# A change to a kernel

A Trainium2 kernel in raw Bass for eight cores. Each change is traced through the code before it is run; then its result is given, and at the end why.

## The kernel

This version passes the check below. Parts that the changes do not touch are left out, as marked.

~~~python
import numpy as np
import concourse.bass as bass
import concourse.mybir as mybir
from concourse.bass_utils import run_bass_kernel_spmd
from contextlib import ExitStack
F32 = mybir.dt.float32
BF16 = mybir.dt.bfloat16
I32 = mybir.dt.int32
ALU = mybir.AluOpType
ACT = mybir.ActivationFunctionType
AX = mybir.AxisListType
NCORES = 8
B_ALL, T, D = 32, 64, 128
B = B_ALL // NCORES
TOK = B * T
LN_EPS, HEAD_EPS = 1e-5, 1e-6
GE = "sem-ge"
MAGIC = 1.5 * 2.0 ** 23
BIG = 1e30
SPLIT = T // 2
# ... lines 21 to 23 left out
NB = B * SPLIT
E, HID = 8, 256
KH = HID // 128
FF, RANK = 512, 32
FB = FF // 128
R, DR = 16, 8
GRP = T // 4
NH, DH = 4, 32
HEADS, HD, NK = 16, 8, 5
HH = HEADS // 2
PTS = HEADS * NK
PAIRS = B // 2
def spread(ap, axis, n):
    shape = list(ap.shape)
    return ap.unsqueeze(axis).broadcast_to(shape[:axis] + [n] + shape[axis:])
def cut(i, n):
    return slice(i * n, i * n + n)
# ... lines 41 to 62 left out
def build(nc, w, mask, out):
    ctx = ExitStack()
    with ctx:
        def sb(name, shape, dt=F32):
            return ctx.enter_context(nc.sbuf_tensor(name, shape, dt))
        def sem(name):
            return ctx.enter_context(nc.semaphore(name))
        ps = ctx.enter_context(nc.psum_tensor("ps", [128, 8, 512], F32))
        v, loaded = {}, {}
        tiles = {}
        for pack, parts in PACKS.items():
            tiles[pack] = sb("pack_" + pack, [128, sum(c for _, _, c in parts)])
            loaded[pack] = sem("loaded_" + pack)
# ... lines 76 to 80 left out
        mask_loaded = sem("mask_loaded")
        out_stored = sem("out_stored")
# ... lines 83 to 87 left out
        cT = v["cT"]
        ident = v["ident"]
# ... lines 90 to 98 stand in the diff
            counts["v"] += 1
            ins.then_inc(v_step, 1)
        def end(ins):
# ... lines 102 to 108 left out
        LNB = 3
        ln_q, ln_r = sb("ln_q", [128, TOK]), sb("ln_r", [128, TOK])
# ... lines 111 to 120 stand in the diff
            yield h + 1
            nc.scalar.activation(ln_r[:, 0:cols], ps[:, LNB, 256:256 + cols], ACT.Sqrt, bias=eps[:, :]).wait_op(ln_var, n + 1, GE).then_inc(ln_std, 1)
        def ln_vector(dve, n, cols, dst):
            begin(nc.vector.reciprocal(ln_r[:, 0:cols], ln_r[:, 0:cols]).wait_op(ln_std, n + 1, GE))
# ... lines 125 to 128 left out
            end(nc.vector.tensor_tensor(dst, c, r, ALU.mult)).then_inc(ln_done, 1)
        def drain(work):
            for _ in work:
                pass
        HAT = NK * HH * T
# ... lines 134 to 153 left out
        STEPS = 4 * 4
# ... lines 155 to 162 left out
        (a1_proj_ready, a1_proj_copied, a1_scored, a1_vt_ready, a1_v_copied, a1_max_ready, a1_shifted, a1_exp_ready, a1_rcp_ready,
         a1_prob_ready, a1_turned, a1_pt_copied, a1_attended, a1_o_copied, a1_out_ready, a1_sum_ready) = [sem("a1_" + s) for s in (
             "proj_ready", "proj_copied", "scored", "vt_ready", "v_copied", "max_ready", "shifted", "exp_ready", "rcp_ready",
             "prob_ready", "turned", "pt_copied", "attended", "o_copied", "out_ready", "sum_ready")]
        v8_zeroed, a1_rest_ready, a1_rest_copied = sem("v8_zeroed"), sem("a1_rest_ready"), sem("a1_rest_copied")
        def a1_project_rows(bank, m, rows, t0, t1):
            src = xn if m == A1_Q else cT
# ... lines 170 to 247 left out
        def a1_values(dve, h):
            if h >= 1:
                dve.wait_ge(a1_attended, h)
            for r in range(2):
                half = slice(64 * r, 64 * r + 64)
                src = ps[half, A1_VT, 0:256].rearrange("p (g j d) -> p j g d", g=2, j=4)[:, :, :, 0:DR]
# ... lines 254 to 258 left out
        def a1_add(dve, part):
            r = ROUNDS[part]
            y = ps[:, A1_OUT, 0:64 * len(r)].rearrange("p (h j x) -> p j h x", j=B, x=STEPS)
            xs = x.rearrange("p (j h x) -> p j h x", j=B, x=STEPS)[:, :, r.start:r.stop, :]
            dve.wait_ge(a1_out_ready, part + 1)
            for j in range(B):
                ins = nc.vector.scalar_tensor_tensor(xs[:, j], y[:, j], v["bo"], xs[:, j], ALU.add, ALU.add)
# ... lines 266 to 277 left out
        def a1_copy_attended(act, h):
            act.wait_ge(a1_attended, h + 1)
            for g in range(4):
                for r in range(2):
                    src = ps[32 * r:32 * r + 32, A1_AV, :].rearrange("p (n k g t) -> p n k g t", n=8, k=4, g=4)[:, :, :, g, :]
# ... lines 283 to 311 left out
        def f2_vector(dve, at, part):
# ... lines 313 to 320 left out
            xs = x_bt[:, :, t0:t1]
            nc.vector.scalar_tensor_tensor(xs, ps[:, 3, 256:256 + n].rearrange("p (b t) -> p b t", b=B), v["b2"], xs, ALU.add,
                                           ALU.add).wait_op(f2_out_ready, part + 1, GE).then_inc(x_done, 1)
        def f2_scalar(act, at, part):
# ... lines 325 to 328 left out
            for k in range(FB):
                nc.scalar.activation(f2_h[:, k, 0:n], ps[:, 3 + k, 0:n], ACT.Gelu_apprx_tanh,
                                     bias=v["b1"][:, k:k + 1]).wait_op(f2_h_ready, FB * part + k + 1, GE).then_inc(f2_gelu_ready, 1)
# ... lines 332 to 497 left out
            nc.tensor.matmul(ps[:, SC, L_TOTAL:L_TOTAL + 1], v["mean"], l_pone[:, :], start=True, stop=True)
# ... lines 499 to 516 left out
        def l_fill(count):
            for _ in range(count):
                nc.tensor.matmul(ps[:, SC, 128:128 + FILL], l_fill16[:, 0:128], l_fill16[:, 0:FILL], start=True, stop=True)
# ... lines 520 to 564 left out
        def l_step_vector(dve, t, meanwhile):
# ... lines 566 to 568 left out
            begin(nc.vector.transpose(l_ot[:, :], l_tt[:, 3, :]).wait_op(l_o_ready, t + 1, GE))
# ... lines 570 to 579 left out
            nc.vector.scalar_tensor_tensor(l_y[:, :], ctxt[t % 2], l_rcp[:, :], l_hp[:, :], ALU.mult, ALU.add).wait_op(l_ctx_ready, t + 1, GE).then_inc(l_y_ready, 1)
            nc.vector.transpose(l_yt[:, :], l_y[:, :]).wait_op(l_y_ready, t + 1, GE).then_inc(l_yt_ready, 1)
            meanwhile(3 * t + 2)
        def l_step_scalar(act, t, meanwhile):
# ... lines 584 to 587 left out
            nc.scalar.activation(l_p[:, :], score, ACT.Exp, bias=l_nmax[:, :], accum_out=l_sum[:, :]).wait_op(l_max_ready, t + 1, GE).then_inc(l_exp_ready, 1)
            meanwhile(3 * t + 1)
            nc.scalar.activation(l_attn[:, t, :], l_yt[:, 0:B], ACT.Tanh).wait_op(l_yt_ready, t + 1, GE).then_inc(l_attn_ready, 1)
            meanwhile(3 * t + 2)
        GATE_BANK, UP_BANK, MIX_OUT = (4, 5), 6, 7
# ... lines 593 to 601 left out
        (mx_routed, mx_weights, mx_turned, mx_wrow_ready, mx_spread, mx_xw_ready, mx_gate_ready, mx_up_ready, mx_tanh_ready, mx_product, mx_hid_ready,
         mx_down, mx_picked) = [sem("mx_" + s) for s in ("routed", "weights", "turned", "wrow_ready", "spread", "xw_ready", "gate_ready", "up_ready", "tanh_ready",
                                                         "product", "hid_ready", "down", "picked")]
        ROUTE = 4
        LN_MIX8 = ln_index(2, 0)
        ITEMS = [E] + list(range(E))
# ... lines 608 to 610 left out
        m_shifted, m_exp_ready = sem("m_shifted"), sem("m_exp_ready")
        def mx_picks_gpsimd(pool):
            pick3 = mx_pick[PICK_PARTS]
            pstep(pool, nc.gpsimd.tensor_copy(mx_ident[:, :], ident))
            nc.gpsimd.tensor_copy(mx_pick[1][:, :, :], spread(ident[0:E, 0:E], 2, 128)).then_inc(mx_picked, 1)
            rows = PICK_PARTS * E
            pstep(pool, nc.gpsimd.tensor_copy(pick3[:, :, :], spread(ident[0:rows, 0:E], 2, 128)))
            for part in range(1, PICK_PARTS):
                pstep(pool, nc.gpsimd.tensor_tensor(pick3[:, :, :], pick3[:, :, :], spread(ident[0:rows, cut(part, E)], 2, 128), ALU.add))
            nc.gpsimd.engine_nop().then_inc(mx_picked, 1)
        def mx_sizes(c, second):
            if second:
# ... lines 623 to 633 stand in the diff
            s = "2" if second else "1"
            have(pe, "moe" + s)
            pe.wait_ge(mx_picked, 2)
            nln = LN_MIX8 if second else ln_index(c, 0)
            pe.wait_ge(ln_done, nln + 1)
            for i in range(tiles_):
                mm = nc.tensor.matmul(ps[0:size, LNB, cut(i, E)], mx_xn[:, cut(i, size)], v["router" + s], start=True, stop=True)
            mm.then_inc(mx_routed, 1)
            def weight(kind, e, k):
                if e == E:
# ... lines 644 to 649 stand in the diff
                                          start=True, stop=True)
# ... lines 651 to 656 stand in the diff
                nc.tensor.matmul(ps[:, spread_bank[e % ahead], 0:cols], mx_pick[parts][:, e, :], mx_wrow[0:parts * E, 0:cols],
                                 start=True, stop=True).then_inc(mx_spread, 1)
            def down(i):
                e = ITEMS[i]
# ... lines 661 to 693 left out
                    down(i - 1)
            yield q + len(ITEMS) + 1
# ... lines 696 to 702 stand in the diff
            have(dve, "moe" + s)
            nln = LN_MIX8 if second else ln_index(c, 0)
            dve.wait_ge(ln_done, nln + 1)
# ... lines 706 to 714 left out
            def product(i):
# ... lines 716 to 721 left out
                nc.vector.tensor_tensor(mx_hid[i % 2][:, 0:KH * cols], th, ps[:, up_bank[i % ahead], 0:KH * cols], ALU.mult).wait_op(mx_up_ready, 9 * n + i + 1, GE).then_inc(mx_hid_ready, 1)
# ... lines 723 to 733 left out
            nc.vector.tensor_copy(mx_wrow[0:parts * E, 0:cols], ps[0:parts * E, LNB, 64:64 + cols]).then_inc(mx_wrow_ready, 1)
# ... lines 735 to 746 left out
            xs = x_bt[:, :, r0:r1]
            nc.vector.tensor_tensor(xs, ps[:, MIX_OUT, 0:cols].rearrange("p (b t) -> p b t", b=B), xs, ALU.add).then_inc(x_done, 1)
# ... lines 749 to 773 left out
        def m8_route(h, dve, logits, tiles_, size, n):
# ... lines 775 to 801 left out
            end(ins).then_inc(mx_weights, 1)
# ... lines 803 to 813 left out
        (l5_set, l5_gates, l5_gcopied, l5_abs, l5_logf_ready, l5_run, l5_gf, l5_rows, l5_nm_ready, l5_qk, l5_mb, l5_fmb, l5_log, l5_d, l5_c, l5_sums, l5_en_ready,
         l5_abs_ready, l5_h_ready) = [sem("l5_" + s) for s in ("set", "gates", "gcopied", "abs", "logf_ready", "run", "gf", "rows", "nm_ready", "qk", "mb", "fmb", "log",
                                                               "d", "c", "sums", "en_ready", "abs_ready", "h_ready")]
        gw = v["gw"].rearrange("p (k n) -> p k n", k=3)
        l5_pre = sem("l5_pre")
        def l5_setup_gpsimd(pool):
# ... lines 820 to 823 left out
            for i in range(PAIRS):
                nc.gpsimd.tensor_tensor(l5_k[:, i], spread(cT[:, cut(i, KEYS)], 1, NH), spread(v["heads"], 2, KEYS), ALU.mult).then_inc(l5_set, 1)
# ... lines 826 to 832 left out
        def l5_pre_vector(dve):
            have(dve, "mid")
            src = ps[:, 5, 0:PAIRS * 2 * NH].rearrange("p (i n) -> p i n", i=PAIRS)
            begin(nc.vector.tensor_tensor(l5_gpre[:, :, :], src, spread(v["gb"], 1, PAIRS), ALU.add).wait_op(l5_pre, 1, GE))
        SCORES = (2, 1, 1, 4)
        def l5_tensor(pe, h0, c):
            a0, a1 = RANGE_A[c]
            nq = 2 * (a1 - a0)
            pe.wait_ge(ln_done, ln_index(c, 1) + 1)
# ... lines 842 to 844 left out
            heads = iter([(i, h) for i in range(PAIRS) for h in range(NH)])
# ... lines 846 to 849 left out
                    if h == NH - 1:
                        mm.then_inc(l5_qk, 1)
# ... lines 852 to 857 stand in the diff
            yield h0 + 3
            pe.wait_ge(l5_gf, 2 * c + 2)
            for k, src in enumerate((l5_g, l5_f)):
# ... lines 861 to 873 left out
                if i == 0:
                    yield h0 + 5
# ... lines 876 to 887 stand in the diff
            cols = PAIRS * nq
            gate = l5_gate
# ... lines 890 to 899 left out
            begin(nc.vector.tensor_tensor_scan(l5_nm[:, :], v["reset"], ps[0:NH, LNB, 0:TOK], -BIG, ALU.add, ALU.max).wait_op(l5_rows, c + 1, GE))
            step(nc.vector.tensor_tensor(l5_fm[:, :], ps[0:NH, LNB, TOK:2 * TOK], l5_nm[:, :], ALU.add))
            end(nc.vector.tensor_scalar(l5_nm[:, :], l5_nm[:, :], -1.0, None, ALU.mult)).then_inc(l5_nm_ready, 1)
            causal = v["causal"].rearrange("p (b t) -> p b t", b=2)[:, :, a0:a1]
            for i in range(PAIRS):
                e = l5_e[i][:, :, 0:nq]
                yield h0 + 4 + i
                begin(nc.vector.tensor_tensor(e, ps[:, 6 + i, 0:NH * nq].rearrange("p (h s) -> p h s", h=NH), spread(l5_g[:, i, :], 2, nq), ALU.add).wait_op(l5_mb, 2 * c + i + 1, GE))
                end(nc.vector.tensor_tensor(e.rearrange("p h (b t) -> p h b t", b=2), e.rearrange("p h (b t) -> p h b t", b=2), spread(causal, 1, NH), ALU.min)).then_inc(l5_log, 1)
# ... lines 909 to 915 left out
            dve.wait_ge(l5_abs_ready, c + 1)
# ... lines 917 to 920 left out
            end(nc.vector.tensor_tensor(l5_h[:, 0:cols], ps[:, 6, 0:cols], n, ALU.mult)).then_inc(l5_h_ready, 1)
        def l5_scalar(act, h0, c):
# ... lines 923 to 930 left out
            nc.scalar.activation(fa, fa, ACT.Ln, bias=1.0).wait_op(l5_abs, 3 * c + 2, GE).then_inc(l5_abs, 1)
# ... lines 932 to 935 left out
            nc.scalar.activation(l5_en[:, 0:cols], ps[:, LNB, 0:cols], ACT.Exp, scale=-1.0).wait_op(l5_fmb, c + 1, GE).then_inc(l5_en_ready, 1)
            yield h0 + 7
            nc.scalar.activation(l5_n[:, 0:cols], ps[:, 6, 256:256 + cols], ACT.Abs).wait_op(l5_sums, 2 * c + 2, GE).then_inc(l5_abs_ready, 1)
        hn = sb("hn", [128, PAIRS * QA])
        def l5_add_vector(dve, c):
            a0, a1 = RANGE_A[c]
            xs = x_bt[:, :, a0:a1]
# ... lines 943 to 953 left out
        (b6_wstep, b6_wsum, b6_w_ready, b6_padded, b6_x_turned, b6_xq_ready, b6_xq_turned, b6_xqt_ready, b6_up, b6_u_ready, b6_mid, b6_conv, b6_tanh, b6_silu,
         b6_h_turned, b6_hq_ready, b6_hq_turned, b6_hqt_ready, b6_out) = [sem("b6_" + s) for s in (
# ... lines 956 to 968 left out
        def b6_weights(dve, at):
            begin(nc.vector.tensor_scalar(b6_mean[:, :], ps[:, 7, 500:502], 1.0 / (D * FF), 1e-5, ALU.mult, ALU.max).wait_op(b6_wsum, 1, GE))
            step(nc.vector.reciprocal(b6_wscale[:, :], b6_mean[:, :]))
            for k in range(2):
# ... lines 973 to 977 left out
                end(nc.vector.tensor_scalar(b6_w[k], b6_w[k], -1.0, b6_mean[:, k:k + 1], ALU.max, ALU.mult)).then_inc(b6_w_ready, 1)
        def quantise(c, turned, m, dst, src, size, groups, least, back):
            amax, scale, worth = [t[m][0:size, 0:groups] for t in (b6_amax, b6_scale, b6_back)]
            begin(nc.vector.tensor_reduce(amax, src, AX.X, ALU.max, apply_absolute_value=True).wait_op(turned, c + 1, GE))
# ... lines 982 to 991 left out
        def b6_tensor(pe, h, c):
            a0, a1 = RANGE_A[c]
            size = 2 * (a1 - a0)
            cols = PAIRS * size
            pe.wait_ge(ln_done, ln_index(c, 3) + 1)
# ... lines 997 to 1002 stand in the diff
                mm = nc.tensor.transpose(ps[:, 5, cut(i, size)], b6_xq[0:size, i, :], ident[0:size, 0:size])
            mm.then_inc(b6_xq_turned, 1)
            yield h + 2
            pe.wait_ge(b6_w_ready, 2)
            pe.wait_ge(b6_xqt_ready, c + 1)
# ... lines 1008 to 1023 stand in the diff
                mm = nc.tensor.matmul(ps[:, 6, 0:NB], b6_w[1][:, cut(k, 128)], b6_hqt[:, cut(k, NB)], start=k == 0, stop=k == FB - 1)
            mm.then_inc(b6_out, 1)
        def b6_vector(dve, h6, c):
# ... lines 1027 to 1030 left out
            src = ps[0:size, 4, 0:PAIRS * D].rearrange("p (i d) -> p i d", i=PAIRS)
            quantise(c, b6_x_turned, 0, b6_xq[0:size], src, size, PAIRS, 1e-5, 1.0).then_inc(b6_xq_ready, 1)
            for k in range(FB):
# ... lines 1034 to 1036 left out
                begin(nc.vector.scalar_tensor_tensor(y, b6_u[:, k, :, r0:r1], taps[:, k, 0:1], y, ALU.mult, ALU.add).wait_op(b6_mid, FB * c + k + 1, GE))
                end(nc.vector.scalar_tensor_tensor(y, b6_u[:, k, :, r0 + 2:r1 + 2], taps[:, k, 2:3], y, ALU.mult, ALU.add)).then_inc(b6_conv, 1)
# ... lines 1039 to 1044 left out
            xs = x_bt[:, :, r0:r1]
            nc.vector.tensor_tensor(xs, ps[:, 6, 0:NB].rearrange("p (b t) -> p b t", b=B), xs, ALU.add).wait_op(b6_out, c + 1, GE).then_inc(x_done, 1)
        def b6_scalar(act, h, c):
# ... lines 1048 to 1051 left out
            nc.scalar.copy(b6_xqt[:, 0:cols], ps[:, 5, 0:cols]).wait_op(b6_xq_turned, c + 1, GE).then_inc(b6_xqt_ready, 1)
            yield h + 2
            act.wait_ge(b6_padded, 1)
            for k in range(FB):
                nc.scalar.copy(b6_u[:, k, :, a0 + 1:a1 + 1], ps[:, 6 + k // 2, cut(k % 2, cols)].rearrange("p (b t) -> p b t", b=B)).wait_op(b6_up, FB * c + 2 * (k // 2) + 2, GE).then_inc(b6_u_ready, 1)
            yield h + 3
            for k in range(FB):
                nc.scalar.activation(b6_h[:, k, :].rearrange("p (b t) -> p b t", b=B), b6_u[:, k, :, r0 + 1:r1 + 1], ACT.Identity,
                                     scale=taps[:, k, 1:2], bias=v["cb"][:, k:k + 1]).wait_op(b6_u_ready, FB * c + k + 1, GE).then_inc(b6_mid, 1)
            yield h + 5
            nc.scalar.activation(b6_th[:, :], b6_h[:, :, :].rearrange("p k n -> p (k n)"), ACT.Tanh, scale=0.5).wait_op(b6_conv, FB * (c + 1), GE).then_inc(b6_tanh, 1)
            yield h + 7
            nc.scalar.copy(b6_hqt[:, :], ps[:, 5, :]).wait_op(b6_hq_turned, c + 1, GE).then_inc(b6_hqt_ready, 1)
        d7_xn = sb("d7_xn", [128, NB])
        d7_q = sb("d7_q", [128, NB])
# ... lines 1067 to 1069 left out
        d7_vb = sb("d7_vb", [128, B, 4, 2, 32])
# ... lines 1071 to 1073 left out
        d7_hat = [shared[:, cut(k, HAT)].rearrange("p (n m) -> p n m", m=T) for k in range(2)]
        d7_prod = shared[:, cut(2, HAT)].rearrange("p (n m) -> p n m", m=T)
        d7_at = [sb(f"d7_at{k}", [128, 4 * NB]) for k in range(2)]
        d7_ctx = sb("d7_ctx", [128, NB])
        d7_sc, d7_mx, d7_sum, d7_rcp = [[sb(f"d7_{k}{i}", [128, n]) for i in range(2)] for k, n in (("sc", NK * HH), ("mx", HH), ("sum", HH), ("rcp", HH))]
        (d7_kv, d7_kt_ready, d7_vr_ready, d7_kb_ready, d7_vb_ready, d7_len_ready, d7_qp, d7_q_ready, d7_off, d7_ix_ready, d7_scored, d7_first_hat, d7_share, d7_abs, d7_hat_ready, d7_prod_ready,
         d7_shift, d7_exp, d7_att, d7_w, d7_w_last, d7_summed, d7_at_copied, d7_attended, d7_ctx_copied, d7_out) = [sem("d7_" + s) for s in (
             "kv", "kt_ready", "vr_ready", "kb_ready", "vb_ready", "len_ready", "qp", "q_ready", "off", "ix_ready", "scored", "first_hat", "share", "abs", "hat_ready", "prod_ready",
# ... lines 1082 to 1087 stand in the diff
                yield at + 1 + b // 2
                for dup in range(2):
                    mm = nc.tensor.matmul(ps[64 * dup:64 * dup + 64, LNB, cut(b, D)], cT[:, cut(b, T)], v["v_w"], start=True, stop=True)
            mm.then_inc(d7_kv, 1)
        def d7_pre_vector(dve, at):
            nc.vector.tensor_scalar(d7_kt[:, :], ps[:, 4, 0:TOK], v["k_b"], None, ALU.add).wait_op(d7_kv, 1, GE).then_inc(d7_kt_ready, 1)
            yield at + 2
            nc.vector.tensor_tensor(d7_vr[:, :, :], ps[:, LNB, :].rearrange("p (b d) -> p b d", b=B), spread(v["v_b"], 1, B), ALU.add).wait_op(d7_kv, 2, GE).then_inc(d7_vr_ready, 1)
            begin(nc.vector.tensor_copy(d7_maskf[:, :], mask_rows[:, :]).wait_op(mask_loaded, 16, GE))
# ... lines 1097 to 1099 left out
        def d7_setup_gpsimd(pool):
            pool.wait_ge(d7_kt_ready, 1)
            for b in range(B):
                nc.gpsimd.tensor_tensor(d7_kb[:, b], spread(d7_kt[:, cut(b, T)], 1, 4), spread(v["kmask"], 2, T), ALU.mult).then_inc(d7_kb_ready, 1)
            pool.wait_ge(d7_vr_ready, 1)
            vmask = v["vmask"].rearrange("p (j h) -> p j h", j=2)
            for b in range(B):
                for jj in range(2):
# ... lines 1108 to 1123 stand in the diff
            def attend(hh):
                pe.wait_ge(d7_at_copied, 2 * c + hh + 1)
                for b in range(B):
                    for jj in range(2):
# ... lines 1128 to 1135 stand in the diff
                    yield h + W_AT + 4 * hh + turn
                    if pr % 2 == 0:
                        if c == hh == 1 and pr == 2:
                            pe.wait_ge(d7_w_last, 1)
                        else:
# ... lines 1141 to 1147 stand in the diff
                    attend(hh)
            if c == 1:
# ... lines 1150 to 1156 stand in the diff
            return engine.tensor_tensor(d7_hat[hh][:, :, :].rearrange("p (k h) m -> p k h m", k=NK)[:, first:end, :, :], spread(points, 3, T),
                                        spread(spread(v["keys"], 1, HH), 1, end - first), ALU.subtract)
        def weigh_points(engine, hh, part):
            some = slice(HH // 2 * part, HH // 2 * part + HH // 2)
            hat = d7_hat[hh][:, :, :].rearrange("p (k h) m -> p k h m", k=NK)[:, :, some, :]
            return engine.tensor_tensor(hat, hat, spread(d7_sc[hh][:, :].rearrange("p (k h) -> p k h", k=NK)[:, :, some], 3, T), ALU.mult)
        def d7_vector(dve, h, c):
# ... lines 1164 to 1170 stand in the diff
            step(nc.vector.tensor_scalar(y, y, MAGIC, length, ALU.subtract, ALU.mult))
            step(nc.vector.tensor_tensor(r, ix, y, ALU.subtract))
# ... lines 1173 to 1178 left out
            end(nc.vector.tensor_scalar(ix, r, 0.5, None, ALU.mult)).then_inc(d7_ix_ready, 1)
            dve.wait_ge(d7_ix_ready, c + 1)
            if c == 1:
                dve.wait_ge(d7_summed, 1)
# ... lines 1183 to 1185 left out
                end(nc.vector.tensor_scalar(hat, hat, 1.0, 0.0, ALU.add, ALU.max)).then_inc(d7_first_hat, 1)
            def product(hh, g):
                q, (first, end) = 4 * c + 2 * hh + g, POINTS[g]
                some = slice(HH * first, HH * end)
                if g == 0:
                    dve.wait_ge(d7_scored, c + 1)
# ... lines 1192 to 1198 stand in the diff
                some = slice(HH * first, HH * end)
                begin(nc.vector.tensor_reduce(d7_sc[hh][:, some], d7_prod[:, some, :], AX.X, ALU.add).wait_op(d7_prod_ready, q + 1, GE))
            def shift(hh):
                sc = d7_sc[hh][:, :].rearrange("p (k h) -> p k h", k=NK)
                step(nc.vector.tensor_reduce(d7_mx[hh][:, :], d7_sc[hh][:, :].rearrange("p (k h) -> p h k", k=NK), AX.X, ALU.max))
                end(nc.vector.tensor_tensor(sc, sc, spread(d7_mx[hh][:, :], 1, NK), ALU.subtract)).then_inc(d7_shift, 1)
            def softmax(hh):
                u = 2 * c + hh
                sc = d7_sc[hh][:, :].rearrange("p (k h) -> p k h", k=NK)
                begin(nc.vector.tensor_reduce(d7_sum[hh][:, :], d7_sc[hh][:, :].rearrange("p (k h) -> p h k", k=NK), AX.X, ALU.add).wait_op(d7_exp, u + 1, GE))
                step(nc.vector.reciprocal(d7_rcp[hh][:, :], d7_sum[hh][:, :]))
                end(nc.vector.scalar_tensor_tensor(sc, sc, 0.5, spread(d7_rcp[hh][:, :], 1, NK), ALU.mult, ALU.mult)).then_inc(d7_att, 1)
# ... lines 1211 to 1225 left out
            if c == 1:
                dve.wait_ge(d7_att, 2 * c + 2)
                weigh_points(nc.vector, 1, 1).then_inc(d7_w_last, 1)
            yield h + W_AT + 9
# ... lines 1230 to 1239 stand in the diff
                    buffer = d7_hat[hh][:, HH * first:HH * end, :].rearrange("p a b -> p (a b)")
                    if q == 4:
                        continue
                    yield h + 4 + 4 * hh + 2 * g
                    act.wait_ge(d7_share, q + 1 - c)
                    nc.scalar.activation(buffer, buffer, ACT.Abs).then_inc(d7_abs, 1)
                    yield h + 5 + 4 * hh + 2 * g
                    nc.scalar.activation(buffer, buffer, ACT.Relu, scale=-1.0, bias=1.0).wait_op(d7_abs, q + 1 - c, GE).then_inc(d7_hat_ready, 1)
                if hh == 1:
                    for k in range(2):
                        yield h + 11 + 4 * k
                        nc.scalar.activation(d7_sc[k][:, :], d7_sc[k][:, :], ACT.Exp, scale=0.5 * HD ** -0.5).wait_op(d7_shift, 2 * c + k + 1, GE).then_inc(d7_exp, 1)
# ... lines 1252 to 1260 stand in the diff
                if c == 1:
                    pool.wait_ge(d7_summed, hh + 1)
                for g in range(1 if c == 1 and hh == 0 else 0, 2):
                    distances(nc.gpsimd, hh, g).then_inc(d7_share, 1)
            for hh in range(2):
                pool.wait_ge(d7_att, 2 * c + hh + 1)
                for part in range(1 if c == hh == 1 else 2):
                    weigh_points(nc.gpsimd, hh, part).then_inc(d7_w, 1)
        def width(c, second):
            r0, r1 = (RANGE_B if second else RANGE_A)[c]
            return r0, r1, B * (r1 - r0)
        ALL, WIDE = (0, 1, 2), (0, 2)
        NORM, AT = 2, {}
        SLOTS = [0]
        for stage, units, thirds in (("norm4", NORM, ALL), ("mix4", len(ITEMS) + 3, WIDE), ("norm5", NORM, ALL), ("lstm5", 8, ALL), ("heads5", NORM, ALL),
                                     ("norm6", NORM, ALL), ("ffn6", 9, WIDE), ("norm7", NORM, ALL), ("attn7", W_AT + 10, ALL), ("norm8", NORM, ALL),
                                     ("route8", ROUTE, ALL), ("mix8", len(ITEMS) + 2, WIDE)):
            AT[stage] = len(SLOTS)
            for _ in range(units):
                SLOTS.append(next(s for s in range(SLOTS[-1] + 1, SLOTS[-1] + 4) if s % 3 in thirds))
        def later_tensor(pe, c):
            a0, a1, na = width(c, False)
            r0, r1, _ = width(c, True)
            def norm(stage, which, src, cols, *weights):
                yield AT[stage]
                if which == 2:
# ... lines 1287 to 1293 stand in the diff
            yield from norm("norm5", 1, x_bt[:, :, a0:a1], na)
            yield AT["lstm5"]
            yield from l5_tensor(pe, AT["lstm5"], c)
            yield from norm("heads5", 2, l5_h[:, 0:na], na, "headcentre", "headmean")
            yield from norm("norm6", 3, x_bt[:, :, a0:a1], na)
# ... lines 1299 to 1306 stand in the diff
                yield AT[stage] + 1
                ln_vector(dve, ln_index(c, which), cols, dst)
            yield 0
            dve.wait_ge(l_attn_ready, a1)
            xs = x_bt[:, :, a0:a1]
            nc.vector.tensor_tensor(xs, xs, l_attn[:, a0:a1, :].rearrange("p t b -> p b t"), ALU.add).then_inc(x_done, 1)
            yield from norm("norm4", 0, na, mx_xn[:, 0:na])
            yield from mx_vector(dve, AT["mix4"], c, False, m4_route)
            yield from norm("norm5", 1, na, l5_xn_bt[:, :, a0:a1])
            yield from l5_vector(dve, AT["lstm5"], c)
            yield from norm("heads5", 2, na, hn[:, 0:na])
            l5_add_vector(dve, c)
# ... lines 1319 to 1325 stand in the diff
            yield from mx_scalar(act, AT["mix4"], c, False)
            yield from ln_scalar(act, AT["norm5"], ln_index(c, 1), na, eps_ln)
            yield from l5_scalar(act, AT["lstm5"], c)
            yield from ln_scalar(act, AT["heads5"], ln_index(c, 2), na, eps_head)
# ... lines 1330 to 1339 stand in the diff
            ln_vector(dve, LN_MIX8, TOK, mx_xn[:, :])
            yield from mx_vector(dve, AT["route8"], 1, True, m8_route)
# ... lines 1342 to 1361 left out
        BESIDE = 3 * RANGE_A[0][1]
        def early_slot(unit):
# ... lines 1364 to 1369 stand in the diff
                    for unit in work:
                        yield slots(unit)
# ... lines 1372 to 1381 left out
        def _(sp):
# ... lines 1383 to 1387 left out
            for pack, pieces in PIECES.items():
                columns = tiles[pack].shape[1]
                cuts = [columns * k // pieces for k in range(pieces + 1)]
                for a, b in zip(cuts, cuts[1:]):
                    step_done += 1
                    sp.wait_ge(l_attn_ready, step_done)
                    sp.dma_start(tiles[pack][:, a:b], w[pack][:, a:b]).then_inc(loaded[pack], 16)
            sp.wait_ge(x_done, MIXED)
# ... lines 1396 to 1398 left out
        def _(pool):
# ... lines 1400 to 1410 left out
        def _(pe):
            have(pe, "first")
            drain(ln_tensor(pe, 0, 0, x, TOK))
            have(pe, "attn")
            a1_project(pe, A1_ORDER.index(A1_K))
            pe.wait_ge(ln_done, 1)
            a1_project(pe, A1_ORDER.index(A1_Q))
            drain(early_tensor(pe, 0))
# ... lines 1419 to 1421 left out
            pe.wait_ge(ln_done, 3)
            l_gates_x(0).then_inc(l_gates_ready, 1)
            rest, meanwhile, pending = in_thirds((early_tensor(pe, 1), early_slot), (prepare_tensor(pe), early_slot), (later_tensor(pe, 0), later_slot))
            for t in range(T):
                if t + 1 == RANGE_0[1][0]:
# ... lines 1427 to 1433 stand in the diff
            nc.vector.memset(eps_ln[:, :], LN_EPS).then_inc(consts_ready, 1)
            nc.vector.memset(eps_head[:, :], HEAD_EPS).then_inc(consts_ready, 1)
            ln_vector(dve, 0, TOK, xn[:, :])
# ... lines 1437 to 1439 left out
            drain(early_vector(dve, 0))
            rest, meanwhile, _ = in_thirds((early_vector(dve, 1), early_slot), (prepare_vector(dve), early_slot), (later_vector(dve, 0), later_slot))
# ... lines 1442 to 1448 stand in the diff
            act.wait_ge(consts_ready, 2)
            drain(ln_scalar(act, 0, 0, TOK, eps_ln))
            drain(early_scalar(act, 0))
            rest, meanwhile, _ = in_thirds((early_scalar(act, 1), early_slot), (later_scalar(act, 0), later_slot))
# ... lines 1453 to 1459 stand in the diff
    head = np.kron(np.eye(NH, dtype=np.float32), np.ones((DH, DH), np.float32))
    tri = np.kron(np.eye(2, dtype=np.float32), np.triu(np.ones((T, T), np.float32)))
# ... lines 1462 to 1491 left out
def laid_out(a):
    col = lambda n: a[n].reshape(-1, 128).T
# ... lines 1494 to 1545 left out
    at = 0
# ... lines 1547 to 1562 left out
    for core in range(NCORES):
# ... lines 1564 to 1575 left out
~~~

## The check

Each version is built for the chip and then run in the instruction-level simulator with its race detector on. The run must end, and the outputs must be finite and agree with the reference within bounds. A version can fail by a data race, a semaphore race, a deadlock, NaN or inf, wrong values, a read of memory that it has not written, or a refusal by the build. The simulator fills memory that was never written with NaN and refuses most reads of bytes that still belong to an earlier tile. The race detector takes semaphore waits and drains, with what follows from them, as order. Queue order serves between TensorE's matmuls and transposes, except in the row-tile case below; on another engine it does not order a compute instruction's write after an earlier compute instruction's read, whatever the distance. It also counts as data races, when nothing orders them, two engines on one PSUM bank and 32-partition quadrant, reads included; two matmuls from different row tiles of one tiling mode into one bank and quadrant; and two Pool instructions in which different Q7 cores both read or both write the same 16 partitions, the cores being counted from each operand's start partition. A wait on an engine's compute instruction covers its earlier compute instructions. Most reads of SBUF or PSUM bytes last written under another tensor's name are refused, padding included.

## Change 1, to the kernel above

~~~diff
--- before.py
+++ after.py
@@ -90,9 +90,9 @@
         eps_ln, eps_head = sb("eps_ln", [128, 1]), sb("eps_head", [128, 1])
         consts_ready = sem("consts_ready")
         x_done = sem("x_done")
-        MIXED = 4 + 5 * 2 + 1
+        MIXED = 4 + 4 * 2 + 1
         def done(c, stage):
-            return 2 * c + stage if stage < 3 else 4 + 5 * c + stage - 2
+            return 2 * c + stage if stage < 3 else 4 + 4 * c + stage - 2
         v_step, p_step = sem("v_step"), sem("p_step")
         counts = {"v": 0, "p": 0}
         def begin(ins):
@@ -111,10 +111,16 @@
         ln_centred, ln_squared, ln_var, ln_std, ln_done = [sem("ln_" + s) for s in ("centred", "squared", "var", "std", "done")]
         def ln_index(c, which):
             return 5 + 5 * c + which
-        def ln_tensor(pe, h, n, src, cols, centre="centre", mean="mean"):
+        def ln_tensor(pe, h, n, src, cols, centre="centre", mean="mean", alone=False):
             nc.tensor.matmul(ps[:, LNB, 0:cols], v[centre], src, start=True, stop=True).then_inc(ln_centred, 1)
             yield h + 1
+            if alone:
+                l_fill(1)
             nc.tensor.matmul(ps[:, LNB, 256:256 + cols], v[mean], ln_q[:, 0:cols], start=True, stop=True).wait_op(ln_squared, n + 1, GE).then_inc(ln_var, 1)
+            if alone:
+                l_fill(3)
+                pe.wait_ge(ln_std, n + 1)
+                l_fill(5)
         def ln_scalar(act, h, n, cols, eps):
             yield h
             nc.scalar.activation(ln_q[:, 0:cols], ps[:, LNB, 0:cols], ACT.Square).wait_op(ln_centred, n + 1, GE).then_inc(ln_squared, 1)
@@ -623,11 +629,11 @@
                 return PAIRS, NB, 2
             a0, a1 = RANGE_A[c]
             return PAIRS, 2 * (a1 - a0), c
-        def mx_banks(c):
-            return ((UP_BANK,), (LNB,)) if c == 0 else ((UP_BANK, 0), (LNB, 1))
+        def mx_banks(second):
+            return ((UP_BANK, 0), (LNB, 1)) if second else ((UP_BANK,), (LNB,))
         def mx_tensor(pe, h, c, second):
             tiles_, size, n = mx_sizes(c, second)
-            up_bank, spread_bank = mx_banks(c)
+            up_bank, spread_bank = mx_banks(second)
             ahead = len(up_bank)
             cols = tiles_ * size
             parts = PICK_PARTS if second else 1
@@ -644,6 +650,10 @@
                     return v[kind + s + "s"][:, cut(k, 128)]
                 return v[kind + s][:, HID * e + 128 * k:HID * e + 128 * k + 128]
             def turn():
+                if second and c == 1:
+                    l_fill(6)
+                    pe.wait_ge(m_shifted, 1)
+                    l_fill(4)
                 pe.wait_ge(mx_weights, n + 1)
                 for i in range(tiles_):
                     mm = nc.tensor.matmul(ps[0:parts * E, LNB, 64 + size * i:64 + size * i + size], mx_wtok[0:size, i, 0:parts * E], mx_ident[0:size, 0:size],
@@ -651,6 +661,8 @@
                 mm.then_inc(mx_turned, 1)
             def spread_weight(e):
                 if e == 0:
+                    if second and c == 1:
+                        l_fill(2)
                     pe.wait_ge(mx_wrow_ready, n + 1)
                 if e >= ahead:
                     pe.wait_ge(mx_xw_ready, 9 * n + 2 + e - ahead)
@@ -696,7 +708,7 @@
             down(len(ITEMS) - 1)
         def mx_vector(dve, h, c, second, route):
             tiles_, size, n = mx_sizes(c, second)
-            up_bank, spread_bank = mx_banks(c)
+            up_bank, spread_bank = mx_banks(second)
             ahead = len(up_bank)
             cols = tiles_ * size
             s = "2" if second else "1"
@@ -852,6 +864,8 @@
             scores(SCORES[0])
             yield h0 + 1
             scores(SCORES[1])
+            if c == 1:
+                l_fill(3)
             yield h0 + 2
             nc.tensor.matmul(ps[:, 7, 64:64 + PAIRS * NH], v["tri"], l5_logf[:, :, :].rearrange("p a b -> p (a b)"), start=True, stop=True).wait_op(l5_logf_ready, c + 1, GE).then_inc(l5_run, 1)
             scores(SCORES[2])
@@ -876,12 +890,17 @@
             nc.tensor.matmul(ps[:, LNB, 0:PAIRS * nq].rearrange("p (b t) -> p b t", b=B), v["pick32"], fm_bt[:, :, a0:a1], start=True, stop=True).then_inc(l5_fmb, 1)
             for i in range(PAIRS):
                 yield h0 + 6 + i
+                if c == 1 and i == 0:
+                    l_fill(2)
                 pe.wait_ge(l5_c, 2 * c + i + 1)
                 for k in range(2):
                     for h in range(NH):
                         left = v["ctok"][:, D * i + DH * h:D * i + DH * h + DH] if k == 0 else l5_ones[:, :]
                         mm = nc.tensor.matmul(ps[DH * h:DH * h + DH, 6, 256 * k + nq * i:256 * k + nq * i + nq], left, l5_e[i][:, h, 0:nq], start=True, stop=True)
                 mm.then_inc(l5_sums, 1)
+            if c == 1:
+                pe.wait_ge(l5_abs_ready, c + 1)
+                l_fill(6)
         def l5_vector(dve, h0, c):
             a0, a1 = RANGE_A[c]
             nq = 2 * (a1 - a0)
@@ -997,6 +1016,8 @@
             for i in range(PAIRS):
                 mm = nc.tensor.transpose(ps[0:size, 4, cut(i, D)], b6_xn[:, cut(i, size)], ident)
             mm.then_inc(b6_x_turned, 1)
+            if c == 1:
+                l_fill(6)
             yield h + 1
             pe.wait_ge(b6_xq_ready, c + 1)
             for i in range(PAIRS):
@@ -1008,16 +1029,25 @@
             for k in range(FB):
                 mm = nc.tensor.matmul(ps[:, 6 + k // 2, cut(k % 2, cols)], b6_w[0][:, cut(k, 128)], b6_xqt[:, 0:cols], start=True, stop=True)
                 mm.then_inc(b6_up, 1)
+            if c == 1:
+                pe.wait_ge(b6_u_ready, FB * (c + 1))
+                l_fill(4)
+                pe.wait_ge(b6_conv, FB * (c + 1))
+                l_fill(4)
             yield h + 6
             pe.wait_ge(b6_silu, c + 1)
             for k in range(FB):
                 mm = nc.tensor.transpose(ps[:, 4, cut(k, NB)], b6_h[:, k, :], ident)
             mm.then_inc(b6_h_turned, 1)
+            if c == 1:
+                l_fill(7)
             yield h + 7
             pe.wait_ge(b6_hq_ready, c + 1)
             for k in range(FB):
                 mm = nc.tensor.transpose(ps[:, 5, cut(k, NB)], b6_hq[:, cut(k, 128)], ident)
             mm.then_inc(b6_hq_turned, 1)
+            if c == 1:
+                l_fill(1)
             yield h + 8
             pe.wait_ge(b6_hqt_ready, c + 1)
             for k in range(FB):
@@ -1082,6 +1112,8 @@
              "shift", "exp", "att", "w", "w_last", "summed", "at_copied", "attended", "ctx_copied", "out")]
         POINTS = [(0, 2), (2, NK)]
         W_AT = 13
+        D7_MISC, D7_Q, D7_OFF, D7_CTX, D7_OUT = 2, 0, 128, 256, 384
+        d7_added = sem("d7_added")
         def d7_pre_tensor(pe, at):
             nc.tensor.matmul(ps[:, 4, 0:TOK], v["k_w"], cT, start=True, stop=True).then_inc(d7_kv, 1)
             for b in range(B):
@@ -1108,16 +1140,18 @@
                     nc.gpsimd.tensor_tensor(d7_vb[:, b, :, jj, :].rearrange("p x (h d) -> p x h d", h=4), d7_vr[:, b, :].rearrange("p (x h d) -> p x h d", x=4, h=4),
                                             spread(spread(vmask[:, jj, :], 1, 4), 3, HD), ALU.mult).then_inc(d7_vb_ready, 1)
         def d7_tensor(pe, h, c):
-            nc.tensor.matmul(ps[:, LNB, 0:NB], v["q_w"], d7_xn[:, :], start=True, stop=True).wait_op(ln_done, ln_index(c, 4) + 1, GE).then_inc(d7_qp, 1)
+            if c == 0:
+                pe.wait_ge(l_y_ready, T)
+            nc.tensor.matmul(ps[:, D7_MISC, D7_Q:D7_Q + NB], v["q_w"], d7_xn[:, :], start=True, stop=True).wait_op(ln_done, ln_index(c, 4) + 1, GE).then_inc(d7_qp, 1)
             yield h + 1
-            nc.tensor.matmul(ps[:, LNB, 256:256 + PTS], d7_q[:, :], v["off_w"], start=True, stop=True).wait_op(d7_q_ready, c + 1, GE).then_inc(d7_off, 1)
+            nc.tensor.matmul(ps[:, D7_MISC, D7_OFF:D7_OFF + PTS], d7_q[:, :], v["off_w"], start=True, stop=True).wait_op(d7_q_ready, c + 1, GE).then_inc(d7_off, 1)
             pe.wait_ge(d7_kb_ready, B)
             for turn in range(B):
                 yield h + 1 + turn
                 for xx in range(4):
                     b = (xx + turn) % B
                     part = slice(32 * xx, 32 * xx + 32)
-                    mm = nc.tensor.matmul(ps[32 * b:32 * b + 32, 4 + xx, 0:4 * T], d7_q[part, cut(b, SPLIT)],
+                    mm = nc.tensor.matmul(ps[32 * b:32 * b + 32, xx // 2, cut(xx % 2, 4 * T)], d7_q[part, cut(b, SPLIT)],
                                           d7_kb[part, b, :, :].rearrange("p a b -> p (a b)"), start=True, stop=True)
             mm.then_inc(d7_scored, 1)
             pe.wait_ge(d7_vb_ready, 2 * B)
@@ -1128,8 +1162,11 @@
                         for y in range(2):
                             xx = 2 * hh + y
                             col = NB * (2 * y + jj) + SPLIT * b
-                            mm = nc.tensor.matmul(ps[32 * xx:32 * xx + 32, 5, cut(b, SPLIT)], d7_vb[:, b, xx, jj, :], d7_at[hh][:, col:col + SPLIT], start=jj == 0, stop=jj == 1)
+                            mm = nc.tensor.matmul(ps[32 * xx:32 * xx + 32, D7_MISC, D7_CTX + SPLIT * b:D7_CTX + SPLIT * b + SPLIT], d7_vb[:, b, xx, jj, :], d7_at[hh][:, col:col + SPLIT], start=jj == 0, stop=jj == 1)
                 mm.then_inc(d7_attended, 1)
+            if c == 1:
+                pe.wait_ge(d7_att, 2 * c + 1)
+                l_fill(14)
             for hh in range(2):
                 u = 2 * c + hh
                 for turn, pr in enumerate((2, 3, 0, 1) if c == hh == 1 else range(4)):
@@ -1141,7 +1178,7 @@
                             pe.wait_ge(d7_w, min(2 * u + pr // 2 + 1, 7))
                     for k in range(NK):
                         at = HH * k + 2 * pr
-                        mm = nc.tensor.matmul(ps[:, 4 + 2 * hh, cut(pr, NB)], d7_hat[hh][:, at:at + 2, :].rearrange("p a b -> p (a b)"), ident, start=k == 0, stop=k == NK - 1)
+                        mm = nc.tensor.matmul(ps[:, hh, cut(pr, NB)], d7_hat[hh][:, at:at + 2, :].rearrange("p a b -> p (a b)"), ident, start=k == 0, stop=k == NK - 1)
                 mm.then_inc(d7_summed, 1)
                 if c == 0:
                     yield h + W_AT + 4 + 4 * hh
@@ -1150,7 +1187,7 @@
                 attend(0)
                 attend(1)
             yield h + W_AT + 9
-            nc.tensor.matmul(ps[:, 7, 0:NB], v["o_w"], d7_ctx[:, :], start=True, stop=True).wait_op(d7_ctx_copied, c + 1, GE).then_inc(d7_out, 1)
+            nc.tensor.matmul(ps[:, D7_MISC, D7_OUT:D7_OUT + NB], v["o_w"], d7_ctx[:, :], start=True, stop=True).wait_op(d7_ctx_copied, c + 1, GE).then_inc(d7_out, 1)
         def distances(engine, hh, g):
             first, end = POINTS[g]
             points = d7_ix[:, NK * HH * hh:NK * HH * hh + NK * HH].rearrange("p (h k) -> p k h", k=NK)[:, first:end, :]
@@ -1164,7 +1201,7 @@
             yield h + 1
             ix, y, r = d7_ix[:, :], d7_y[:, :], d7_r[:, :]
             length, inverse = d7_len[:, :], d7_linv[:, :]
-            begin(nc.vector.tensor_tensor(ix, ps[:, LNB, 256:256 + PTS], v["off_b"], ALU.add).wait_op(d7_off, c + 1, GE))
+            begin(nc.vector.tensor_tensor(ix, ps[:, D7_MISC, D7_OFF:D7_OFF + PTS], v["off_b"], ALU.add).wait_op(d7_off, c + 1, GE))
             step(nc.vector.tensor_tensor(ix, ix, v["ref"], ALU.add))
             step(nc.vector.tensor_scalar(ix, ix, v["loc"][:, c:c + 1], None, ALU.add))
             step(nc.vector.tensor_scalar(y, ix, inverse, MAGIC, ALU.mult, ALU.add))
@@ -1192,7 +1229,7 @@
                 ready, count = (d7_first_hat, 1) if q == 4 else (d7_hat_ready, q + 1 - c)
                 nc.vector.tensor_tensor(d7_prod[:, some, :].rearrange("p (k x h) m -> p k x (h m)", k=end - first, x=2),
                                         d7_hat[hh][:, some, :].rearrange("p (k x h) m -> p k x (h m)", k=end - first, x=2),
-                                        spread(ps[:, 4 + 2 * hh:6 + 2 * hh, 0:4 * T], 1, end - first),
+                                        spread(ps[:, hh, :].rearrange("p (x m) -> p x m", x=2), 1, end - first),
                                         ALU.mult).wait_op(ready, count, GE).then_inc(d7_prod_ready, 1)
             def total(hh, g):
                 q, (first, end) = 4 * c + 2 * hh + g, POINTS[g]
@@ -1230,10 +1267,10 @@
             dve.wait_ge(d7_out, c + 1)
             r0, r1 = RANGE_B[c]
             xs = x_bt[:, :, r0:r1]
-            nc.vector.scalar_tensor_tensor(xs, ps[:, 7, 0:NB].rearrange("p (b t) -> p b t", b=B), v["o_b"], xs, ALU.add, ALU.add).then_inc(x_done, 1)
+            nc.vector.scalar_tensor_tensor(xs, ps[:, D7_MISC, D7_OUT:D7_OUT + NB].rearrange("p (b t) -> p b t", b=B), v["o_b"], xs, ALU.add, ALU.add).then_inc(d7_added, 1)
         def d7_scalar(act, h, c):
             yield h
-            nc.scalar.activation(d7_q[:, :], ps[:, LNB, 0:NB], ACT.Identity, bias=v["q_b"]).wait_op(d7_qp, c + 1, GE).then_inc(d7_q_ready, 1)
+            nc.scalar.activation(d7_q[:, :], ps[:, D7_MISC, D7_Q:D7_Q + NB], ACT.Identity, bias=v["q_b"]).wait_op(d7_qp, c + 1, GE).then_inc(d7_q_ready, 1)
             for hh in range(2):
                 for g, (first, end) in enumerate(POINTS):
                     q = 4 * c + 2 * hh + g
@@ -1252,9 +1289,9 @@
             for hh in range(2):
                 u = 2 * c + hh
                 yield h + W_AT + 3 + 4 * hh
-                nc.scalar.copy(d7_at[hh][:, :], ps[:, 4 + 2 * hh, :]).wait_op(d7_summed, u + 1, GE).then_inc(d7_at_copied, 1)
+                nc.scalar.copy(d7_at[hh][:, :], ps[:, hh, :]).wait_op(d7_summed, u + 1, GE).then_inc(d7_at_copied, 1)
             yield h + W_AT + 8
-            nc.scalar.copy(d7_ctx[:, :], ps[:, 5, 0:NB]).wait_op(d7_attended, 2 * c + 2, GE).then_inc(d7_ctx_copied, 1)
+            nc.scalar.copy(d7_ctx[:, :], ps[:, D7_MISC, D7_CTX:D7_CTX + NB]).wait_op(d7_attended, 2 * c + 2, GE).then_inc(d7_ctx_copied, 1)
         def d7_gpsimd(pool, c):
             pool.wait_ge(d7_ix_ready, c + 1)
             for hh in range(2):
@@ -1287,7 +1324,10 @@
                     pe.wait_ge(l5_h_ready, c + 1)
                 else:
                     pe.wait_ge(x_done, done(c, (3, 4, None, 5, 6)[which]))
-                yield from ln_tensor(pe, AT[stage], ln_index(c, which), src, cols, *weights)
+                yield from ln_tensor(pe, AT[stage], ln_index(c, which), src, cols, *weights, alone=c == 1)
+            if c == 1:
+                pe.wait_ge(l_attn_ready, T)
+                l_fill(2)
             yield from norm("norm4", 0, x_bt[:, :, a0:a1], na)
             yield AT["mix4"]
             yield from mx_tensor(pe, AT["mix4"], c, False)
@@ -1299,8 +1339,6 @@
             yield AT["ffn6"]
             yield from b6_tensor(pe, AT["ffn6"], c)
             yield from norm("norm7", 4, x_bt[:, :, r0:r1], NB)
-            yield AT["attn7"]
-            yield from d7_tensor(pe, AT["attn7"], c)
         def later_vector(dve, c):
             a0, a1, na = width(c, False)
             def norm(stage, which, cols, dst):
@@ -1319,7 +1357,6 @@
             yield from norm("norm6", 3, na, b6_xn[:, 0:na])
             yield from b6_vector(dve, AT["ffn6"], c)
             yield from norm("norm7", 4, NB, d7_xn[:, :])
-            yield from d7_vector(dve, AT["attn7"], c)
         def later_scalar(act, c):
             _, _, na = width(c, False)
             yield from ln_scalar(act, AT["norm4"], ln_index(c, 0), na, eps_ln)
@@ -1330,10 +1367,14 @@
             yield from ln_scalar(act, AT["norm6"], ln_index(c, 3), na, eps_ln)
             yield from b6_scalar(act, AT["ffn6"], c)
             yield from ln_scalar(act, AT["norm7"], ln_index(c, 4), NB, eps_ln)
-            yield from d7_scalar(act, AT["attn7"], c)
+        def sampled_tensor(pe, c):
+            yield AT["attn7"]
+            yield from d7_tensor(pe, AT["attn7"], c)
         def last_tensor(pe):
-            pe.wait_ge(x_done, done(1, 7))
-            yield from ln_tensor(pe, AT["norm8"], LN_MIX8, x, TOK)
+            yield AT["norm8"]
+            pe.wait_ge(x_done, done(1, 6))
+            pe.wait_ge(d7_added, 2)
+            yield from ln_tensor(pe, AT["norm8"], LN_MIX8, x, TOK, alone=True)
             yield from mx_tensor(pe, AT["route8"], 1, True)
         def last_vector(dve):
             yield AT["norm8"] + 1
@@ -1364,6 +1405,16 @@
             return 3 * (unit // 2) + WIDE[unit % 2]
         def later_slot(unit):
             return SLOTS[unit] + BESIDE
+        def sampled_slot(unit):
+            return 5 * (unit - AT["attn7"]) + 1
+        def beside_slot(unit):
+            return 3 * unit
+        def side_by_side(*works):
+            heads = [(slots, work, next(work, None)) for work, slots in works]
+            while any(unit is not None for _, _, unit in heads):
+                k = min((n for n in range(len(heads)) if heads[n][2] is not None), key=lambda n: heads[n][0](heads[n][2]))
+                slots, work, _ = heads[k]
+                heads[k] = (slots, work, next(work, None))
         def in_thirds(*works):
             def all_of():
                 for work, slots in works:
@@ -1427,7 +1478,8 @@
                     pe.wait_ge(ln_done, 5)
                 l_step_tensor(pe, t, meanwhile, pending)
             drain(rest)
-            drain(later_tensor(pe, 1))
+            side_by_side((sampled_tensor(pe, 0), sampled_slot), (later_tensor(pe, 1), beside_slot))
+            drain(sampled_tensor(pe, 1))
             drain(last_tensor(pe))
         @block.vector
         def _(dve):
@@ -1442,7 +1494,8 @@
             for t in range(T):
                 l_step_vector(dve, t, meanwhile)
             drain(rest)
-            drain(later_vector(dve, 1))
+            side_by_side((d7_vector(dve, AT["attn7"], 0), sampled_slot), (later_vector(dve, 1), beside_slot))
+            drain(d7_vector(dve, AT["attn7"], 1))
             drain(last_vector(dve))
         @block.scalar
         def _(act):
@@ -1453,7 +1506,8 @@
             for t in range(T):
                 l_step_scalar(act, t, meanwhile)
             drain(rest)
-            drain(later_scalar(act, 1))
+            side_by_side((d7_scalar(act, AT["attn7"], 0), sampled_slot), (later_scalar(act, 1), beside_slot))
+            drain(d7_scalar(act, AT["attn7"], 1))
             drain(last_scalar(act))
 def constants():
     eye = np.eye(128, dtype=np.float32)
~~~

### Trace

1. The diff, hunk by hunk.
   - `MIXED` and `done`: x_done now counts 4 per later chunk.
   - `ln_tensor` gains `alone`, with l_fill(1), (3) and (5) and a wait on ln_std.
   - `mx_banks(second)`: banks 0 and 1 only for mix8.
   - `turn` and `spread_weight`: fills, and a wait on m_shifted.
   - `l5_tensor` and `b6_tensor`: fills for c == 1, with waits on l5_abs_ready, b6_u_ready and b6_conv.
   - `D7_MISC = 2`, with columns 0, 128, 256 and 384, and a new semaphore d7_added.
   - d7: the q, off, ctx and out results move to bank 2, and the scores and turned sums move to banks 0 and 1. The readers in `d7_vector` and `d7_scalar` move too, and `d7_tensor` gains a wait on l_y_ready and l_fill(14).
   - `later_*` lose attn7. `sampled_tensor`, `sampled_slot`, `beside_slot` and `side_by_side` are new. Three engine bodies run d7 of chunk 0 beside later chunk 1.

2. x_done count. Each later chunk now increments at the attention add, mix4, the heads add (which must be in the left-out tail of `l5_add_vector`) and the b6 add, so 4. With the early 4, chunk 0 ends at 8 and chunk 1 at 12, and mix8 makes 13. `MIXED = 4 + 8 + 1 = 13`, and `done(1, 6) = 4 + 4 + 4 = 12`. norm7 waits on `done(c, 6)`, which is 8 for c = 0. norm8 adds `pe.wait_ge(d7_added, 2)`. The counts agree.

3. Sizes. B = 4, T = 64, TOK = 256, SPLIT = 32, NB = 128, PTS = 80. In bank 2, Q takes columns 0..127, OFF 128..207, CTX 256..383 and OUT 384..511, within 512 columns. Scores: `xx // 2` gives bank 0 or 1, and `cut(xx % 2, 256)` gives 0..255 or 256..511. The reader `ps[:, hh, :]` split in two by 256 matches. The turned sums use `cut(pr, 128)` for pr 0..3, a full bank. The shapes are legal.

4. Row tiles in the scores. For one turn, xx = 0..3 go to quadrants (xx + turn) % 4, each from row tile 32·xx. Bank 0 takes xx = 0 and 1. In turn 0 they are in quadrants 0 and 1; in turn 1 xx = 0 goes to quadrant 1, where xx = 1 wrote in turn 0. That is another row tile into the same bank and quadrant, where before each xx had its own bank. Question: is it ordered? Between the turns only `yield h + 1 + turn` stands. `for turn in range(B)` yields h+1, h+2, h+3 and h+4, and in `side_by_side` the other work may be issued between, but a yield is no instruction. The Trainium skill's PSUM page says that two TensorE writes from different row tiles of one tiling mode into one bank × quadrant raise a collision. Between turn 0 and turn 1, whatever falls in comes from later_tensor. For c = 0, slots 6, 11, 16 and 21 leave room for waits of chunk 1 that may cover turn 0's matmuls only if a later matmul's completion is waited on. For d7 of chunk 1, `drain(sampled_tensor(pe, 1))` runs the four turns back to back with no wait at all. Turn 0, xx = 1 (rows 32..63, `ps[32:64, 0, 256:512]`) is followed three matmuls later by turn 1, xx = 0 (rows 0..31, `ps[32:64, 0, 0:256]`). Both are in bank 0, quadrant 1, from different row tiles, with no semaphore between them. That is a conflict of the kind the check counts.

5. l_fill against bank 2. It writes `ps[:, SC, 128:128 + FILL]`; the line that sets SC is left out. Question: can its bank be one that d7 does not use? The LSTM steps run beside mix4, l5 and b6, which occupy banks 3 to 7 with Vector and Scalar reads, so SC is most plausibly among 0, 1 and 2, and d7 now takes all three.

6. PE order at the start of `side_by_side`. The first `next` calls give d7 unit AT["attn7"], slot 1. later_tensor runs `wait l_attn_ready, T` and `l_fill(2)`, then yields AT["norm4"] = 1, slot 3. Slot 1: q matmul; next key is 6. Slot 3: the norm4 centring matmul; next unit 2, slot 6. The tie goes to d7: the off matmul (after d7_q_ready), and then, at another slot 6, the turn 0 scores; next key 11. Then norm4 resumes with `if alone: l_fill(1)`, which no wait precedes in that segment.

7. The reader: `nc.vector.tensor_tensor(ix, ps[:, D7_MISC, D7_OFF:...]...).wait_op(d7_off, c + 1, GE)`. It waits on the off matmul, but nothing on PE waits for that read before the fill. If SC is 2, the fill writes from column 128 on, which is OFF itself, in all quadrants, while Vector may be reading. If SC is 0 or 1, the fill lands on turn 0's scores, and later fills run beside Vector's `product` reads of that bank. Each placement leaves an unordered access.

8. ACT's read of Q closes against the off matmul: `wait_op(d7_q_ready, c + 1)` is on it. The out matmul waits on d7_ctx_copied, and the turned sums wait on d7_w or d7_w_last, which follow d7_att and thus the score reads.

9. Deadlock. PE waits for chunk 1 on l5_abs_ready, b6_u_ready and b6_conv, each after the matmuls that feed it, and all three engines order the two works by the same slots. The m_shifted increment is in left-out lines. No cycle appears in the printed lines. d7_added, with 2 increments against a wait of 2, closes.

10. mx_banks: mix4 of chunk 1 now stays on banks 6 and 3 with ahead = 1, on PE and on Vector alike. Its former banks 0 and 1 now belong to d7 of chunk 0. mix8 uses 0 and 1 after d7_added reaches 2, so that sharing closes.

11. Weighing. Steps 4 and 7 both lead to unordered PSUM accesses. The row-tile pair of step 4 depends on no left-out value; the fill of steps 6 and 7 conflicts with a d7 read for each bank the LSTM could plausibly use. Corrupted offsets or scores would also give wrong values, but the race detector should meet the race during the run, before outputs are compared. The forecast is a data race.

Verdict before the run: it fails with a data race (chance of passing: 7 in 100).

### Result

The version failed with a data race.

~~~text
PsumBankConflict: PSUM bank conflict (core 0): DVE READ(ps) and the earlier PE WRITE(ps) both use PSUM bank 2, partitions 0-31, and nothing orders them: the earlier instruction is PE instruction #3600 and engine DVE is only synchronized with PE instructions through #3591.
Prior Instruction I-3992 :  PE Matmult out=[dt.float32@ps_set+1152:[[4096, 128], [1, 384]]] in=[dt.bfloat16@l_fill16_set:[[384, 128], [1, 384]], dt.bfloat16@l_fill16_set:[[384, 128], [1, 128]]] start_tensor_calc=True stop_tensor_calc=True tile_size=(128, 128) tile_position=(0, 0) 
Current Instruction I-5697 : DVE TensorTensor wait:S[d7_off]>=1 out=[dt.float32@d7_ix_set:[[80, 128], [1, 80]]] in=[dt.float32@ps_set+1152:[[4096, 128], [1, 80]], dt.float32@pack_mid_set+3464:[[3702, 128], [1, 80]]] op=AluOpType.add  update:S[v_step]++1
~~~

## Trying a fix

Steps 5 to 7: ps_set+1152 is bank 2, column 128, so SC is 2. PE #3600 is a 384-column l_fill, and DVE, synchronized through #3591, reads OFF. Chunk 1's fills beside d7 must go; norm7's need d7_added. Step 4's row tiles need waits between turns.

~~~diff
--- before.py
+++ after.py
@@ -865,6 +865,4 @@
             yield h0 + 1
             scores(SCORES[1])
-            if c == 1:
-                l_fill(3)
             yield h0 + 2
             nc.tensor.matmul(ps[:, 7, 64:64 + PAIRS * NH], v["tri"], l5_logf[:, :, :].rearrange("p a b -> p (a b)"), start=True, stop=True).wait_op(l5_logf_ready, c + 1, GE).then_inc(l5_run, 1)
@@ -891,6 +889,4 @@
             for i in range(PAIRS):
                 yield h0 + 6 + i
-                if c == 1 and i == 0:
-                    l_fill(2)
                 pe.wait_ge(l5_c, 2 * c + i + 1)
                 for k in range(2):
@@ -899,7 +895,4 @@
                         mm = nc.tensor.matmul(ps[DH * h:DH * h + DH, 6, 256 * k + nq * i:256 * k + nq * i + nq], left, l5_e[i][:, h, 0:nq], start=True, stop=True)
                 mm.then_inc(l5_sums, 1)
-            if c == 1:
-                pe.wait_ge(l5_abs_ready, c + 1)
-                l_fill(6)
         def l5_vector(dve, h0, c):
             a0, a1 = RANGE_A[c]
@@ -1017,6 +1010,4 @@
                 mm = nc.tensor.transpose(ps[0:size, 4, cut(i, D)], b6_xn[:, cut(i, size)], ident)
             mm.then_inc(b6_x_turned, 1)
-            if c == 1:
-                l_fill(6)
             yield h + 1
             pe.wait_ge(b6_xq_ready, c + 1)
@@ -1030,9 +1021,4 @@
                 mm = nc.tensor.matmul(ps[:, 6 + k // 2, cut(k % 2, cols)], b6_w[0][:, cut(k, 128)], b6_xqt[:, 0:cols], start=True, stop=True)
                 mm.then_inc(b6_up, 1)
-            if c == 1:
-                pe.wait_ge(b6_u_ready, FB * (c + 1))
-                l_fill(4)
-                pe.wait_ge(b6_conv, FB * (c + 1))
-                l_fill(4)
             yield h + 6
             pe.wait_ge(b6_silu, c + 1)
@@ -1040,6 +1026,4 @@
                 mm = nc.tensor.transpose(ps[:, 4, cut(k, NB)], b6_h[:, k, :], ident)
             mm.then_inc(b6_h_turned, 1)
-            if c == 1:
-                l_fill(7)
             yield h + 7
             pe.wait_ge(b6_hq_ready, c + 1)
@@ -1047,6 +1031,4 @@
                 mm = nc.tensor.transpose(ps[:, 5, cut(k, NB)], b6_hq[:, cut(k, 128)], ident)
             mm.then_inc(b6_hq_turned, 1)
-            if c == 1:
-                l_fill(1)
             yield h + 8
             pe.wait_ge(b6_hqt_ready, c + 1)
@@ -1115,4 +1097,5 @@
         D7_MISC, D7_Q, D7_OFF, D7_CTX, D7_OUT = 2, 0, 128, 256, 384
         d7_added = sem("d7_added")
+        d7_turned = sem("d7_turned")
         def d7_pre_tensor(pe, at):
             nc.tensor.matmul(ps[:, 4, 0:TOK], v["k_w"], cT, start=True, stop=True).then_inc(d7_kv, 1)
@@ -1149,4 +1132,6 @@
             for turn in range(B):
                 yield h + 1 + turn
+                if turn > 0:
+                    pe.wait_ge(d7_turned, (B - 1) * c + turn)
                 for xx in range(4):
                     b = (xx + turn) % B
@@ -1154,4 +1139,6 @@
                     mm = nc.tensor.matmul(ps[32 * b:32 * b + 32, xx // 2, cut(xx % 2, 4 * T)], d7_q[part, cut(b, SPLIT)],
                                           d7_kb[part, b, :, :].rearrange("p a b -> p (a b)"), start=True, stop=True)
+                if turn < B - 1:
+                    mm.then_inc(d7_turned, 1)
             mm.then_inc(d7_scored, 1)
             pe.wait_ge(d7_vb_ready, 2 * B)
@@ -1325,5 +1312,7 @@
                 else:
                     pe.wait_ge(x_done, done(c, (3, 4, None, 5, 6)[which]))
-                yield from ln_tensor(pe, AT[stage], ln_index(c, which), src, cols, *weights, alone=c == 1)
+                if c == 1 and which == 4:
+                    pe.wait_ge(d7_added, 1)
+                yield from ln_tensor(pe, AT[stage], ln_index(c, which), src, cols, *weights, alone=c == 1 and which == 4)
             if c == 1:
                 pe.wait_ge(l_attn_ready, T)
~~~

No fill then runs while chunk 0's OFF, CTX or OUT is live. The Vector add falls in slot 111 and norm7 of chunk 1 starts at 114 on PE, so the d7_added wait closes without a cycle. Each turn waits for the one before it, with three increments per chunk. One more semaphore, and buffers shared in left-out lines by the two works now side by side, remain as risks. Chance of passing: 72 in 100.

The patched version passed the check.

The run confirms that the patched version passes; it was not run on a chip. It cures the PSUM race, and the fault of step 4 too, though no run showed that one or tested a hunk alone. It gives up chunk 1's fills from `norm4` to the end of `b6_tensor`, with their waits on `l5_abs_ready`, `b6_u_ready`, `b6_conv` and `ln_std`, and lets each scores turn start only after the turn before it. The `l_fill(2)` after `pe.wait_ge(l_attn_ready, T)` stays, since PE issues it before chunk 0's d7 matmuls, and so do the fills of `norm7`, `norm8`, mix8 and `d7_tensor`.

## Why change 1 failed

The rule is that of the check and of the Trainium skill's PSUM page: two engines on one bank and quadrant need an order, whichever columns they use. `wait_op(d7_off, c + 1, GE)` orders only Vector's read after the off matmul, not a later fill after the read. Before the change d7's results lay in `LNB` and banks 4 to 7, apart from the fill's bank. For the scores the rule is that two row tiles of one tiling mode may not share a bank and quadrant unordered; `4 + xx` gave each row tile its own bank. A chip could be harmed: the fill starts at the very columns Vector reads, so a collision or overwritten offsets can follow. Chip: not run.

The trace in hindsight. The forecast before the run was right. Steps 6 and 7 decided it, and they hold. Step 5 rested on a left-out line and kept SC "among 0, 1 and 2"; the message settles the bank, so step 7's first branch is the real one.

Step 4's second fault was not reported in the failing run. By the code it was there in chunk 1's scores. In chunk 0, PE's wait on `ln_std` in `norm4` falls between turns 0 and 1 and follows a matmul issued after turn 0, so it orders that pair; whether the later turns were ordered rests on left-out lines of `mx_tensor`. The patched version orders the turns with `pe.wait_ge(d7_turned, (B - 1) * c + turn)`; its pass does not show that the detector would have met the fault.

To carry over. When a PSUM result moves to another bank and dummy matmuls are added on PE, work out the dummy write's bank and quadrants, and check that semaphores order each fill against every other engine's access to that bank and quadrant that the merged issue order puts beside it. Where two row tiles of one tiling mode now share a bank and quadrant, look for a semaphore wait or an explicit drain between them.
